# A change to a kernel

A Trainium2 kernel in raw Bass. Each change is traced through the code before it is run; then its result is given, and at the end why.

## The inputs

From the reference program:

~~~python
kernel_name = 'mk_decoder_postln_d2_seqx_r4_aec3b8'
~~~

The reference program's inputs, by name, type and shape:

~~~text
x: float32 [32, 128, 256]
ctx_1024: float32 [32, 128, 256]
mask_BxS2_bk0: bool [32, 128]
L0_attn_a_param: float32 [256]
L0_attn_w_in: float32 [8, 32, 32]
L0_attn_b_in: float32 [8, 32]
L0_attn_w_a: float32 [8, 32, 32]
L0_attn_b_a: float32 [8, 32]
L0_xattn_Wq: float32 [256, 256]
L0_xattn_Wk: float32 [256, 256]
L0_xattn_Wv: float32 [256, 256]
L0_ffn_wg: float32 [256, 8]
L0_ffn_w1: float32 [8, 256, 1024]
L0_ffn_b1: float32 [8, 1024]
L0_ffn_w2: float32 [8, 1024, 256]
L0_ffn_b2: float32 [8, 256]
L1_attn_wq: float32 [256, 2, 128]
L1_attn_wk: float32 [256, 2, 128]
L1_attn_wv: float32 [256, 2, 128]
L1_attn_wo: float32 [2, 128, 256]
L1_xattn_Wq: float32 [256, 256]
L1_xattn_bq: float32 [256]
L1_xattn_Wk: float32 [256, 256]
L1_xattn_bk: float32 [256]
L1_xattn_Wv: float32 [256, 256]
L1_xattn_bv: float32 [256]
L1_xattn_Wo: float32 [256, 256]
L1_xattn_bo: float32 [256]
L1_ffn_hasher_w: float32 [32, 256]
L1_ffn_keys: float32 [64, 32]
L1_ffn_values_down: float32 [64, 256, 32]
L1_ffn_values_up: float32 [64, 32, 256]
L1_ffn_scale: float32 [1]
~~~

## The kernel

This version passes the check below. Parts that the changes do not touch are left out, as marked.

~~~python
from contextlib import ExitStack
import numpy as np
import concourse.bass as bass
from concourse import mybir
F32 = mybir.dt.float32
BF16 = mybir.dt.bfloat16
F32R = mybir.dt.float32r
I32 = mybir.dt.int32
U8 = mybir.dt.uint8
ALU = mybir.AluOpType
ACT = mybir.ActivationFunctionType
AX = mybir.AxisListType.X
P = 128
B, S, D = 32, 128, 256
NC_ = D // P
UB = 2
T = UB * S
UNITS = B // UB
# ... lines 19 to 25 left out
GAMMA, THETA, SCALE_BASE = 0.96875, 10000.0, 512.0
# ... lines 27 to 29 left out
def constants():
# ... lines 31 to 34 left out
    scale = (scale_vec[None, :] ** (pos / f(SCALE_BASE))[:, None]).astype(f)
# ... lines 36 to 104 left out
class Unit:
    def __init__(self, i, c, m=2):
        self.i, self.c, self.m = i, c, m
        self.fixed = isinstance(i, int)
    @property
    def n(self):
        return self.c if self.fixed else self.i * self.m + self.c
    def div(self, k):
        return self.c // k if self.fixed else self.i * (self.m // k) + self.c // k
    @property
    def p(self):
        return self.c % 2
    def back(self, k):
        return Unit(self.i, self.c - k, self.m)
    def at(self, k, count):
        u = self.back(k)
        return u if not u.fixed or 0 <= u.n < count else None
# ... lines 122 to 131 left out
def done(eng, sem, u, per=1):
    if u.fixed and u.n < 0:
        return
    eng.wait_ge(sem, (u.n + 1) * per)
def landed(eng, sems, u, per=1):
    if u.fixed and u.n < 0:
        return
    eng.wait_ge(sems[u.p], (u.div(2) + 1) * (16 * per))
# ... lines 140 to 143 left out
def decoder(nc, a, where, out):
    ctx = ExitStack()
    with ctx:
# ... lines 147 to 155 left out
        def bank(k):
            return psum[:, k, :]
# ... lines 158 to 173 left out
        def table(name):
            at, n = where[name]
            return const[:, at:at + n]
# ... lines 177 to 181 left out
        w.update({n: sb(n, [P, NC_, D]) for n in ("L1_xattn_Wq", "L1_xattn_Wo")})
# ... lines 183 to 185 left out
        VEC_ROWS = 10 + E0 * HID0 // P
        vec_rows = sb("vec_rows", [VEC_ROWS, P])
        vec = sb("vec", [P, VEC_ROWS])
        V_A, V_BIN, V_BQ, V_BK, V_B1 = 0, 2, 6, 8, 10
# ... lines 190 to 193 left out
        kb_par = sb("kb_par", [P, 2, NC_])
        bv2_b = sb("bv2_b", [P, UB * D])
        bo_b = sb("bo_b", [P, D])
# ... lines 197 to 199 left out
        arena_x = Arena(nc, -(-nc.sbuf_base // 32) * 32, sb("arena_x", [P, ARENA_X]), ARENA_X)
# ... lines 201 to 203 left out
        mask_key = sb("mask_key", [P, B])
# ... lines 205 to 301 left out
        def setup_scalar(act):
# ... lines 303 to 306 left out
            nc.scalar.activation(sp_tmp[:, 0, :], vec[:, V_A:V_A + 2], ACT.Abs).then_inc(s_act_setup, 1)
            act.wait_ge(s_act_setup, 1)
            nc.scalar.activation(sp_tmp[:, 1, :], sp_tmp[:, 0, :], ACT.Exp, scale=-1.0).then_inc(s_act_setup, 1)
            act.wait_ge(s_act_setup, 2)
            nc.scalar.activation(sp_tmp[:, 2, :], sp_tmp[:, 1, :], ACT.Ln, bias=1.0).then_inc(s_act_setup, 1)
# ... lines 312 to 317 left out
        def setup_vector(dve):
# ... lines 319 to 321 left out
            nc.vector.tensor_copy(vec[:, :], bank(7)[:, 0:VEC_ROWS]).then_inc(s_vec, 1)
            dve.wait_ge(s_vec, 1)
            nc.vector.tensor_scalar(hgate_b[:, :], vec[:, V_BIN:V_BIN + 4], 0.5, None, ALU.mult).then_inc(s_setup, 1)
# ... lines 325 to 327 left out
            nc.vector.tensor_copy(mask_key[:, :], bank(6)[:, 0:B]).then_inc(s_mask, 1)
# ... lines 329 to 337 left out
        def setup_tables(dve):
            dve.wait_ge(s_tables, 16)
            nc.vector.tensor_scalar(kb_par[:, 0, :], vec[:, V_BK:V_BK + 2], table("even_heads"), None,
                                    ALU.mult).then_inc(s_setup, 1)
            nc.vector.tensor_scalar(kb_par[:, 1, :], vec[:, V_BK:V_BK + 2], table("odd_heads"), None,
                                    ALU.mult).then_inc(s_setup, 1)
            nc.vector.tensor_copy(causal_bf[:, :], table("causal")).then_inc(s_setup, 1)
# ... lines 345 to 380 left out
        def to_feature(dst, src):
            for c in range(NC_):
                for b in range(UB):
                    ins = nc.tensor.transpose(dst[:, c * T + b * S:c * T + (b + 1) * S],
                                              src[:, b, c * P:(c + 1) * P], ident)
            return ins
        def project_features(dst, name, src):
            for m in range(NC_):
                for c in range(NC_):
                    ins = nc.tensor.matmul(dst[:, m * T:(m + 1) * T], w[name][:, c, m * P:(m + 1) * P],
                                           src[:, c, :], start=(c == 0), stop=(c == NC_ - 1))
            return ins
# ... lines 393 to 398 left out
        def chunks(ap):
            return ap.rearrange("p (c t) -> p c t", c=NC_)
# ... lines 401 to 414 left out
        def carry(pool, k):
            nc.gpsimd.tensor_tensor(pool_cell[:, k:k + 1], pool_cell[:, 7:8], pool_cell[:, 7:8], ALU.add)
# ... lines 417 to 473 left out
        def a_tensor(pe):
# ... lines 475 to 483 left out
            def step(t):
# ... lines 485 to 515 left out
                if u4:
# ... lines 517 to 520 left out
                    project(bank(5), "L0_xattn_Wk", A["cF"][:, u4.p], par=True).then_inc(a_k, 1)
# ... lines 522 to 528 left out
                if u4:
                    done(pe, a_x1F, u4)
                    done(pe, a_qp, u4.back(1), 2)
                    project(bank(4), "L0_xattn_Wq", A["x1F"][:, u4.p], par=True).then_inc(a_q, 1)
                if u6:
                    done(pe, a_x2, u6)
                    done(pe, a_x2F, u6.back(1))
                    to_feature(bank(0), A["x2"][:, u6.p]).then_inc(aT_x2, 1)
                if u3:
                    done(pe, a_x1, u3)
                    to_feature(bank(1), A["x1"][:, u3.p]).then_inc(aT_x1, 1)
# ... lines 540 to 557 left out
                if u3:
# ... lines 559 to 561 left out
                    to_feature(bank(3), A["cx"][:, u3.p]).then_inc(aT_c, 1)
                if u0:
                    landed(pe, a_in, u0)
                    done(pe, a_thx, u0.back(1))
                    to_feature(bank(2), A["x"][:, u0.p]).then_inc(aT_x, 1)
# ... lines 567 to 572 left out
        def a_scalar(act):
            act.wait_ge(s_setup, N_DECAY)
            act.wait_ge(a_init, 2)
            def step(t):
                u0, u1, u2, u3, u4, u6 = (t.at(k, UNITS) for k in (0, 1, 2, 3, 4, 6))
                if u2:
                    done(act, a_min, u2)
                    done(act, a_mg, u2.back(2))
                    nc.scalar.activation(A["m"][:, u2.p], A["a"][:, u2.p], ACT.Square, scale=0.5).then_inc(a_sq, 1)
                    done(act, a_sq, u2)
                    nc.scalar.activation(A["m"][:, u2.p], A["m"][:, u2.p], ACT.Sqrt, bias=0.25,
                                         scale=-1.0).then_inc(a_rt, 1)
                if u1:
                    done(act, a_gate, u1)
                    for c in range(NC_):
                        ins = nc.scalar.activation(A["tha"][:, u1.p, c, :], bank(3)[:, c * T:(c + 1) * T], ACT.Tanh,
                                                   bias=hgate_b[:, 2 + c:3 + c], scale=0.5)
                    ins.then_inc(a_tha, 1)
                    done(act, a_g1, u1.back(2))
                    for c in range(NC_):
                        ins = nc.scalar.activation(A["thx"][:, u1.p, c, :], bank(2)[:, c * T:(c + 1) * T], ACT.Tanh,
                                                   bias=hgate_b[:, c:c + 1], scale=0.5)
# ... lines 595 to 598 left out
                    for c in range(NC_):
                        ins = nc.scalar.activation(A["a"][:, u1.p, c, :], A["tha"][:, u1.p, c, :], ACT.Exp,
                                                   bias=ndecay[:, c:c + 1], scale=ndecay[:, c:c + 1])
                    ins.then_inc(a_dec, 1)
                    done(act, a_u, u1.back(2))
                    for c in range(NC_):
                        ins = nc.scalar.activation(seq(A["inv"][:, u1.p, c, :])[:, :, 1:S],
                                                   seq(A["tha"][:, u1.p, c, :])[:, :, 0:S - 1], ACT.Exp,
                                                   bias=pdecay[:, c:c + 1], scale=pdecay[:, c:c + 1])
                    ins.then_inc(a_inv, 1)
                if u6:
                    done(act, aT_x2, u6)
                    done(act, a_logit, u6.back(2))
                    nc.scalar.activation(A["x2F"][:, u6.p], chunks(bank(0)), ACT.Copy).then_inc(a_x2F, 1)
                if u3:
                    done(act, aT_x1, u3)
                    done(act, a_q, u3.back(2))
                    nc.scalar.activation(A["x1F"][:, u3.p], chunks(bank(1)), ACT.Copy).then_inc(a_x1F, 1)
                if u6:
                    done(act, a_logit, u6)
                    nc.scalar.activation(logits[:, bass.ds(u6.n * UB, UB), :],
                                         bank(7)[:, 256:256 + UB * E0].rearrange("p (b e) -> p b e", e=E0),
                                         ACT.Copy).then_inc(a_lg, 1)
                if u4:
                    done(act, a_v, u4)
                    done(act, a_ret, u4.back(2))
                    nc.scalar.activation(A["v"][:, u4.p], seqs(bank(6)), ACT.Copy).then_inc(a_vs, 1)
                if u3:
# ... lines 627 to 629 left out
                    nc.scalar.activation(A["cF"][:, u3.p], chunks(bank(3)), ACT.Copy).then_inc(a_cF, 1)
                if u0:
                    done(act, aT_x, u0)
                    done(act, a_r1, u0.back(2))
                    nc.scalar.activation(A["xF"][:, u0.p], chunks(bank(2)), ACT.Copy).then_inc(a_xF, 1)
# ... lines 635 to 851 left out
        def r_ranks(pe):
            pe.wait_ge(r_v, RV_ONEHOT)
            oh = R["oh"].rearrange("p c b e -> p (c b e)")
            nc.tensor.matmul(bank(0), table("before"), oh, start=True, stop=True)
            nc.tensor.matmul(bank(1), table("ones"), oh, start=True, stop=True).then_inc(r_rank, 1)
# ... lines 857 to 866 left out
        KV_FIRST = 9
# ... lines 868 to 890 left out
        def kv_scalar(act):
            def step(u):
                done(act, kv_p, u)
                landed4(act, kv_st, u.back(4))
                nc.scalar.activation(KV["kv"][:, u.c % 4, 0], bank(2 + 2 * u.p), ACT.Copy).then_inc(kv_s, 1)
                nc.scalar.activation(KV["kv"][:, u.c % 4, 1], bank(3 + 2 * u.p), ACT.Copy).then_inc(kv_s, 1)
            for n in range(KV_FIRST):
                step(Unit(0, n, 4))
        def r_sync(sp):
# ... lines 900 to 903 left out
            def step(t):
# ... lines 905 to 907 left out
                if u2:
                    done(sp, kv_s, u2, 2)
                    sp.dma_start(kv_d[u2.n], KV["kv"][:, u2.c % 4]).then_inc(kv_st[u2.c % 4], 16)
# ... lines 911 to 949 left out
        def m_gpsimd(pool):
# ... lines 951 to 953 left out
            for n in range(TILES):
                u = Unit(0, n)
                done(pool, m_T, u.back(2))
                for q in range(MS):
                    at = n * MS + q
                    nc.gpsimd.indirect_dma_start(
                        out=M["x"][:, u.p, q, :], out_offset=None, in_=x2_d.rearrange("b s d -> (b s) d"),
                        in_offset=bass.IndirectOffsetOnAxis(ap=slot_row[:, at:at + 1], axis=0),
# ... lines 962 to 973 left out
        def m_tensor(pe):
            pe.wait_ge(kv_s, 2 * KV_FIRST)
            def step(t):
# ... lines 977 to 996 left out
                if u0:
                    landed(pe, m_in, u0, MS)
# ... lines 999 to 1014 left out
        def m_scalar(act):
            def step(t):
                u = t.at(1, TILES)
                if u:
                    if u.c % 2 == 0:
                        act.wait_ge(m_b1, u.div(2) + 1)
                    for m in range(HC):
# ... lines 1022 to 1026 left out
                        nc.scalar.activation(M["hr"][:, m % 4, :], bank(2 + m % 4), ACT.Relu,
                                             bias=b1_e[:, (u.c // 2) % 2, m:m + 1]).then_inc(m_hs, 1)
                        if m == 0:
                            done(act, m_yp, u.back(1))
                        nc.scalar.activation(M["h"][:, 0, m, :], bank(2 + m % 4), ACT.Relu,
                                             bias=b1_e[:, (u.c // 2) % 2, m:m + 1]).then_inc(m_hh, 1)
                u0 = t.at(0, TILES)
                if u0:
                    done(act, m_T, u0)
                    done(act, m_hp, u0.back(2), HC)
                    for c in range(NC_):
                        nc.scalar.activation(M["xF"][:, u0.p, 0, c, :], bank(c), ACT.Copy).then_inc(m_xh, 1)
# ... lines 1039 to 1051 left out
        def m_vector(dve):
            def step(t):
                u = t.at(1, TILES)
                if u:
                    v = u.back(-2)
                    more = not (v.fixed and v.n >= TILES)
                    if u.c % 2 == 0:
                        done(dve, m_hs, u.back(3), HC)
                        nc.vector.tensor_scalar(b1_e[:, (u.c // 2) % 2, :],
                                                vec[:, bass.ds(u.div(2) * HC + V_B1, HC)], 0.0, None,
# ... lines 1062 to 1077 left out
                if u:
                    done(dve, m_yp, u)
                    landed(dve, m_st, u.back(2))
                    for k in range(2):
                        nc.vector.tensor_tensor(M["y"][:, u.p, 2 * k:2 * k + 2, :], seqs(bank(6 + k)),
                                                b2_b[:, bass.ds(u.div(2), 1), :].broadcast_to([P, 2, D]),
                                                ALU.add).then_inc(m_y, 1)
            for k in range(M_BEFORE, 2 * PIECES):
                split_piece(dve, Unit(0, 0), k // PIECES, k % PIECES)
# ... lines 1087 to 1098 left out
        C = {}
        for n in ("x2", "v", "x4"):
# ... lines 1101 to 1130 left out
        KV_REST = UNITS - KV_FIRST
        arena_x.reset(9216)
        KV["cF_rest"] = arena_x.take([P, KV_REST, NC_, T])
        arena_x.reset(13312)
        KV["kv_rest"] = arena_x.take([P, 4, 2, NC_ * T])
        kr_in, kr_st = [sem(f"kr_in_{k}") for k in range(KV_REST)], [sem(f"kr_st_{k}") for k in range(4)]
# ... lines 1137 to 1140 left out
        def kv_rest_tensor(pe):
            for k in range(KV_REST):
                pe.wait_ge(kr_in[k], 16)
                done(pe, kr_s, Unit(0, k - 2), 2)
                project_features(bank(4 + 2 * (k % 2)), "L1_xattn_Wk", KV["cF_rest"][:, k])
                project_rows(bank(5 + 2 * (k % 2)), "L1_xattn_Wv", KV["cF_rest"][:, k]).then_inc(kr_p, 1)
            pe.wait_ge(kr_s, 2 * KV_REST)
        def kv_rest_scalar(act):
            for k in range(KV_REST):
                act.wait_ge(kr_p, k + 1)
                landed4(act, kr_st, Unit(0, k - 4, 4))
                for j in range(2):
                    nc.scalar.activation(KV["kv_rest"][:, k % 4, j], bank(4 + 2 * (k % 2) + j),
                                         ACT.Copy).then_inc(kr_s, 1)
                act.wait_ge(kr_s, 2 * (k + 1))
                act.dma_start(kv_d[KV_FIRST + k], KV["kv_rest"][:, k % 4]).then_inc(kr_st[k % 4], 16)
        def c_sync(sp):
            def step(t):
                if t.fixed and t.n < 2:
                    for k in ((0, 1), range(2, KV_REST))[t.n]:
# ... lines 1161 to 1166 left out
                if u:
                    done(sp, c_x4, u)
                    sp.dma_start(x4_u[u.n], C["x4"][:, u.p]).then_inc(c_st[u.p], 16)
                if t.fixed and t.n == 0:
                    sp.dma_start(X["mask_u8"], a["mask"].rearrange("(a b) s -> a (b s)", a=1)
                                 .broadcast_to([P, B * S])).then_inc(x_mask_in, 16)
                if t.fixed and t.n == UNITS:
                    for k in range(4):
                        sp.wait_ge(kr_st[k], 16 * ((KV_REST + 3 - k) // 4))
                    for k in range(E_EARLY):
                        e_load(sp, Unit(0, k, 4))
# ... lines 1178 to 1190 left out
        def ln_result(act, u, src, dst, stats, sems):
            done(act, sems[2], u, 2)
            for b in range(UB):
                ins = nc.scalar.activation(dst[:, b, :], src[:, b, :], ACT.Identity, scale=stats[:, b, 8:9],
                                           bias=stats[:, b, 11:12])
            ins.then_inc(sems[3], 1)
        def c_gpsimd(pool):
# ... lines 1198 to 1200 left out
            def step(t):
# ... lines 1202 to 1204 left out
                if u:
                    landed(pool, c_y, u.back(2), 4)
                    nc.gpsimd.tensor_copy(c_idx_t[:, u.p], slot_g[:, :, bass.ds(u.n * UB, UB)]).then_inc(c_idx, 1)
                    done(pool, c_idx, u)
                    carry(pool, 2)
                    done(pool, c_mix, u.back(2), 2)
                    carry(pool, 3)
                    for k in range(TOP0):
                        for b in range(UB):
                            nc.gpsimd.indirect_dma_start(
                                out=C["y"][:, u.p, k, b, :], out_offset=None, in_=y_d,
                                in_offset=bass.IndirectOffsetOnAxis(ap=c_idx_t[:, u.p, k, b:b + 1], axis=0),
                                ).then_inc(c_y[u.p], 16)
                if u0:
                    root_and_shift(pool, u0, C_st3, ln3)
# ... lines 1220 to 1225 stand in the diff
        def c_tensor(pe):
            kv_rest_tensor(pe)
            def project(u, k, name, s_out, read):
                for r in read:
# ... lines 1230 to 1235 left out
            def step(t):
                u1, u2, u3 = (t.at(k, UNITS) for k in (2, 3, 4))
                if u1:
                    done(pe, c_x3, u1)
                    done(pe, c_x3F, u1.back(1))
                    to_feature(bank(0), C["x3"][:, u1.c % 4]).then_inc(c_x3T, 1)
# ... lines 1242 to 1250 left out
                if u2:
# ... lines 1252 to 1259 left out
                    for b in range(UB):
                        for h in range(H1):
                            n = b * H1 + h
                            ins = nc.tensor.matmul(bank(4)[:, n * S:(n + 1) * S],
                                                   C["q"][:, u2.p, h, b * S:(b + 1) * S],
# ... lines 1265 to 1270 stand in the diff
                    done(pe, c_pTs, u3)
                    done(pe, c_vs, u3)
                    done(pe, c_os, u3.back(1))
                    for b in range(UB):
# ... lines 1275 to 1286 left out
                if u3:
                    done(pe, c_r4, u3.back(1))
                    done(pe, c_os, u3)
                    for b in range(UB):
                        for h in range(H1):
# ... lines 1292 to 1297 stand in the diff
            def step(t):
                u0, u1, u2, u3, u4 = (t.at(k, UNITS) for k in (1, 2, 3, 4, 5))
                if u1:
                    done(act, c_x3T, u1)
                    done(act, c_v, u1.back(1))
                    nc.scalar.activation(C["x3F"], chunks(bank(0)), ACT.Copy).then_inc(c_x3F, 1)
                if u3:
                    done(act, c_pT, u3)
                    done(act, c_o, u3.back(1))
                    nc.scalar.activation(C["pT"], heads(bank(5)), ACT.Copy).then_inc(c_pTs, 1)
                if u4:
                    landed(act, c_st, u4.back(2))
                    ln_result(act, u4, C["r4"], C["x4"][:, u4.p], C_st4, ln4)
                if u1:
                    done(act, c_q, u1)
                    done(act, c_S, u1.back(2))
                    nc.scalar.activation(C["q"][64:P, u1.p], bank(1)[64:P, :].rearrange("p (h t) -> p h t", h=H1),
                                         ACT.Copy).then_inc(c_q2, 1)
                if u3:
                    done(act, c_o, u3)
                    done(act, c_wo, u3.back(1))
                    nc.scalar.activation(C["oF"], chunks(bank(6)), ACT.Copy).then_inc(c_os, 1)
                if u2:
                    done(act, c_sub, u2)
                    done(act, c_pT, u2.back(2))
                    done(act, c_sum, u2.back(2))
                    for n in range(UB * H1):
                        ins = nc.scalar.activation(C["e"][:, u2.p, n, :], heads(bank(4))[:, n, :], ACT.Exp,
# ... lines 1326 to 1331 stand in the diff
                    nc.scalar.activation(C["k"][64:P], bank(2)[64:P, :].rearrange("p (h t) -> p h t", h=H1),
                                         ACT.Copy).then_inc(c_k2, 1)
                if u0:
                    done(act, c_r4, u0.back(4))
                    ln_result(act, u0, C["r"], C["x3"][:, u0.c % 4], C_st3, ln3)
                if u2:
                    done(act, c_sum, u2)
                    for n in range(UB * H1):
                        ins = nc.scalar.activation(C["e"][:, u2.p, n, :], C["e"][:, u2.p, n, :], ACT.Copy,
                                                   scale=C["rec"][:, n:n + 1])
                    ins.then_inc(c_p, 1)
                if u1:
# ... lines 1344 to 1351 stand in the diff
                def tb(name, lo, hi):
                    return table(name)[lo:hi, None, :].broadcast_to([hi - lo, UB * H1, S])
                nc.vector.tensor_tensor(d3[0:64], s3[0:64], tb("rope_cos", 0, 64), ALU.mult)
                nc.vector.tensor_tensor(t3[0:32], s3[32:64], tb("rope_sin", 32, 64), ALU.mult)
                nc.vector.tensor_tensor(t3[32:64], s3[0:32], tb("rope_sin", 0, 32), ALU.mult).then_inc(s_t, 1)
            def mix(u, k):
                for b in range(UB):
                    ins = nc.vector.scalar_tensor_tensor(
                        C["r"][:, b, :], C["y"][:, u.p, k, b, :], gates[:, k, bass.ds(u.n * UB + b, 1)],
                        C["x2"][:, u.p, b, :] if k == 0 else C["r"][:, b, :], ALU.mult, ALU.add)
                ins.then_inc(c_mix, 1)
            def step(t):
# ... lines 1364 to 1372 left out
                if u0:
                    landed(dve, c_in, u0)
                    landed(dve, c_y, u0, 4)
# ... lines 1376 to 1396 left out
                    done(dve, c_S, u1.back(1))
                    done(dve, c_kr, u1.back(1))
                    rope_products(bank(2), C["k"], C["t2k"], c_kt)
                if u2:
                    done(dve, c_ex, u2)
                    done(dve, c_p, u2.back(1))
                    nc.vector.reciprocal(C["rec"], C["sum"][:, u2.p]).then_inc(c_sum, 1)
            pipelined(dve, UNITS, C_LAG, step, unroll=4)
        add("sync", c_sync)
        add("gpsimd", c_gpsimd)
        add("tensor", c_tensor)
        add("scalar", c_scalar)
        add("vector", c_vector)
        arena_x.reset()
        VW = 2 * HD
        X = {}
        X["x4"] = arena_x.take([P, 2, UB, D])
        X["kv"] = arena_x.take([P, 2, 2, NC_ * T])
        X["x4F"] = arena_x.take([P, NC_, T])
        X["mask_u8"] = arena_x.take([P, B * S // 4]).bitcast(U8)
        X["q"] = arena_x.take([P, 4, NC_, T])
        X["k"] = arena_x.take([P, 2, 2, NC_ * T])
        X["mask"] = arena_x.take([P, T]).bitcast(BF16).rearrange("p (u t) -> p u t", u=2)
        X["mask_key"] = arena_x.take([P, 2, UB])
# ... lines 1421 to 1423 left out
        X["xb"] = arena_x.take([P, 4, UB, D])
# ... lines 1425 to 1431 left out
        x_mask_in, x_mask, x_mkey = sem("x_mask_in"), sem("x_mask"), sem("x_mkey")
        X_st = sb("X_st", [P, UB, 10])
        x_in, x_st = sem2("x_in"), sem2("x_st")
        x_xT, x_q, x_S, x_mxT, x_less, x_pv, x_wo = (
            sem("x_" + n) for n in ("xT", "q", "S", "mxT", "less", "pv", "wo"))
        x_xF, x_qs, x_ks, x_ex, x_mT = (
            sem("x_" + n) for n in ("xF", "qs", "ks", "ex", "mT"))
        x_vs, x_mx, x_rec, x_at, x_r, x_xb, x_one = (
            sem("x_" + n) for n in ("vs", "mx", "rec", "at", "r", "xb", "one"))
# ... lines 1441 to 1443 left out
        def seq_done(eng, s, u, b, per=1, k=None):
            if u.fixed and u.n < 0:
                return
            if b < 0:
                u, b = u.back(1), b + 2
                if u.fixed and u.n < 0:
                    return
            eng.wait_ge(s, u.n * (2 * per) + (b * per + (per if k is None else k)))
        E_EARLY = 2
        def e_load(sp, u):
            done(sp, x_xb, u.back(2))
            done(sp, x_xT, u.back(2))
            landed(sp, c_st, u)
            sp.dma_start(X["x4"][:, u.p], x4_u[u.n]).then_inc(x_in[u.p], 16)
            done(sp, x_ks, u.back(2), 4)
            done(sp, x_vs, u.back(2))
            sp.dma_start(X["kv"][:, u.p], kv_d[u.n]).then_inc(x_in[u.p], 16)
# ... lines 1461 to 1463 left out
        def e_sync(sp):
            def step(t):
# ... lines 1466 to 1475 left out
                if t.fixed and t.n == UNITS - 1:
                    d_load(sp, Unit(0, 0, 4))
                    d_load(sp, Unit(0, 1, 4))
            pipelined(sp, UNITS, E_LAG, step, unroll=4, peel=4, tail=E_TAIL)
            e_store(sp, Unit(0, UNITS - 2, 4))
# ... lines 1481 to 1512 stand in the diff
        D0, D1 = Unit(0, 0, 4), Unit(0, 1, 4)
        def e_tensor(pe):
            for part in (c_os, c_ex, c_pTs):
                pe.wait_ge(part, UNITS)
            pe.wait_ge(x_one, 6)
            def scores_and_less(sc, less):
                if less:
                    v, vb, half = less
                    seq_done(pe, x_mT, v, vb)
                    seq_done(pe, x_ex, v, vb, 2, 1) if half else seq_done(pe, x_ex, v, vb - 1, 2)
                    less_quads = (2 * half, 2 * half + 1)
                if sc:
                    u, b, part = sc
                    seq_done(pe, x_mx, u, b - 1, 2, part + 1)
                    if part:
                        seq_done(pe, x_mT, u, b - 1)
                    for quad in (2 * part, 2 * part + 1):
                        row = slice(32 * quad, 32 * quad + 1)
                        nc.tensor.matmul(bank(quad), mask_one[row, :],
                                         X["mask"][row, u.p, None, b * S:(b + 1) * S].broadcast_to([1, 4, S]),
# ... lines 1533 to 1539 left out
                for c in range(NC_):
# ... lines 1541 to 1547 left out
                    if less:
                        for par in range(2):
                            j = 2 * c + par
                            for quad in less_quads:
                                rows = slice(32 * quad, 32 * quad + 32)
                                ins = nc.tensor.matmul(bank(4 + quad % 2)[:, j * S:(j + 1) * S],
                                                       X["k"][rows, v.p, par, c * T + vb * S:c * T + (vb + 1) * S],
                                                       X["q"][rows, v.c % 4, c, vb * S:(vb + 1) * S],
                                                       start=False, stop=(j == 3), skip_group_check=True)
                if sc:
                    got.then_inc(x_S, 1)
                if less:
                    ins.then_inc(x_less, 1)
            def turn_max(u, b):
                seq_done(pe, x_mx, u, b, 2)
                nc.tensor.transpose(bank(3)[:, 0:P], X["mx"][:, b, :], ident).then_inc(x_mxT, 1)
            def values(u, b):
                seq_done(pe, x_ex, u, b, 2)
                seq_done(pe, x_at, u, b - 1)
                for c in range(NC_):
                    for par in range(2):
                        for kind in range(2):
                            for quad in range(4):
                                at = (4 * quad + 2 * c + par) * S
                                left = (X["v"][:, u.p, b, 8 * c + 2 * quad + par, :], X["half"][:, par, :])[kind]
                                ins = nc.tensor.matmul(
                                    bank(7)[32 * quad:32 * quad + 32, (kind * NC_ + c) * S:(kind * NC_ + c + 1) * S],
# ... lines 1575 to 1587 stand in the diff
                if u1:
                    done(pe, x_qs, u1)
                    done(pe, x_ks, u1, 4)
# ... lines 1591 to 1598 stand in the diff
                    d_turn(pe, D0, 6)
                scores_and_less(u1 and (u1, 0, 1), u2 and (u2, 1, 0))
                if u2 and not u1:
                    seq_done(pe, x_mx, u2, 1, 2)
                    d_similar(pe, D0)
# ... lines 1604 to 1610 left out
                else:
                    if u2:
                        seq_done(pe, x_mT, u2, 1)
# ... lines 1614 to 1617 left out
                if u3:
                    if u0:
                        done(pe, x_qs, u0)
                    else:
                        done(pe, d_hF, D0)
                        done(pe, x_r, u3.back(1))
# ... lines 1624 to 1627 left out
                if u2 and not u1:
                    d_weights_turn(pe, D0)
                    d_similar(pe, D1)
                if un:
# ... lines 1632 to 1638 stand in the diff
        def e_scalar(act):
            def exps(u, b, half):
                seq_done(act, x_less, u, b, 2, half + 1)
                seq_done(act, x_pv, u.back(1), b)
                nc.scalar.activation(X["eT"][:, b, half * 1024:(half + 1) * 1024].rearrange("p (q n) -> p q n", q=2),
                                     psum[:, 4:6, :], ACT.Exp, scale=HD ** -0.5,
                                     bias=X["mask_key"][:, u.p, b:b + 1]).then_inc(x_ex, 1)
            def less_rows(u, b):
# ... lines 1647 to 1668 stand in the diff
                    exps(u2, 1, 0)
                if u2 and not u1:
                    d_take_similar(act, D0)
                if u1 and not u0:
# ... lines 1673 to 1677 left out
                if u2 and not u1:
                    d_take_turned(act, D1, 0)
                    d_exp(act, D0)
                    d_high_x5(act, D0)
# ... lines 1682 to 1701 stand in the diff
        def e_residual(dve, u):
            done(dve, x_wo, u)
            done(dve, x_xb, u)
            done(dve, x_x5, u.back(1))
            nc.vector.tensor_tensor(X["r"], seqs(bank(6)), X["xb"][:, u.c % 4], ALU.add).then_inc(x_r, 1)
            done(dve, x_r, u)
            ln_stats(dve, u, X["r"], X_st, ln5)
# ... lines 1709 to 1715 stand in the diff
            for par in range(2):
# ... lines 1717 to 1722 stand in the diff
                seq_done(dve, x_mxT, u.back(1), b)
                quads_ = slice(2 * part, 2 * part + 2)
                nc.vector.tensor_reduce(X["mx"][:, b, :].rearrange("p (q j) -> p q j", q=4)[:, quads_, 0:4],
                                        psum[:, quads_, :].rearrange("p q (k s) -> p q k s", s=S), AX, ALU.max,
                                        negate=True).then_inc(x_mx, 1)
            def normalise(u, b):
                seq_done(dve, x_pv, u, b)
                seq_done(dve, x_at, u, b - 1)
                nc.vector.reciprocal(X["rec"], bank(7)[:, D:2 * D].rearrange("p (c s) -> p c s", c=NC_))\
                    .then_inc(x_rec, 1)
                seq_done(dve, x_rec, u, b)
# ... lines 1734 to 1736 left out
            def step(t):
# ... lines 1738 to 1761 left out
                if u0:
                    landed(dve, x_in, u0, 2)
                    seq_done(dve, x_pv, u0.back(2), 1)
                    for par in range(2):
                        ins = nc.vector.tensor_tensor(
                            X["v"][:, u0.p].rearrange("p b (i k) o -> p (b i) k o", k=2)[:, :, par,
                                                                                       par * HD:(par + 1) * HD],
                            X["kv"][:, u0.p, 1].rearrange("p (i k d) -> p i k d", k=2, d=HD)[:, :, par, :],
                            bv2_b[:, :].rearrange("p (i k d) -> p i k d", k=2, d=HD)[:, :, par, :], ALU.add)
# ... lines 1771 to 1786 left out
        add("vector", e_vector)
# ... lines 1788 to 1835 left out
        def slice_done(eng, s, u, k):
            if k < 0:
                u, k = u.back(1), k + SL
            seq_done(eng, s, u, k // 4, 4, k % 4 + 1)
# ... lines 1840 to 1854 left out
        def d_load(sp, u):
            landed(sp, d_st, u.back(4))
            landed(sp, x_st, u)
# ... lines 1858 to 1872 left out
        def d_sync(sp):
            def step(t):
# ... lines 1875 to 1877 left out
                if t.fixed and t.n == 2:
                    e_store(sp, Unit(0, UNITS - 1, 4))
# ... lines 1880 to 1887 left out
        def d_gpsimd(pool):
            def step(t):
                u2, u3 = t.at(2, UNITS), t.at(3, UNITS)
                for s in range(SL):
# ... lines 1892 to 1896 left out
                    if s == 1 and t.fixed and t.n == 2:
                        rstd(pool, Unit(0, UNITS - 1, 4), X_st, ln5)
# ... lines 1899 to 1901 left out
        def d_turn(pe, u, k):
            landed(pe, d_in, u)
            done(pe, d_xF, u.back(1))
            to_feature(bank(k), K["x5"][:, u.c % 4]).then_inc(d_xT, 1)
# ... lines 1906 to 1929 left out
        def d_tensor(pe):
# ... lines 1931 to 1933 left out
            def up(u, s):
                slice_done(pe, d_gl, u, s)
                if u.fixed and u.n == 0 and s == 0:
                    pe.wait_ge(x_r, UNITS)
                if u.fixed and u.n == 1 and s == 0:
                    seq_done(pe, x_at, Unit(0, UNITS - 1), 1)
# ... lines 1940 to 1947 left out
            def step(t):
                u0, u1, u2, u3 = (t.at(k, UNITS) for k in range(4))
                for s in range(SL):
                    if u2:
# ... lines 1952 to 1954 left out
                        if u2.fixed and u2.n == 0 and s == 2:
                            seq_done(pe, x_ex, Unit(0, UNITS - 1), 1, 2)
# ... lines 1957 to 1970 left out
                    if s == 1 and t.fixed and t.n == 2:
                        e_output(pe, Unit(0, UNITS - 1, 4))
# ... lines 1973 to 1981 left out
        def d_take_turned(act, u, k):
# ... lines 1983 to 1985 left out
            nc.scalar.activation(K["x5F"][:, u.p], chunks(bank(k)), ACT.Copy).then_inc(d_xF, 1)
        def d_take_hash(act, u, k):
            done(act, d_h, u)
            done(act, d_sim, u.back(1))
            nc.scalar.activation(K["hF"], bank(k)[0:PD, 0:T], ACT.Copy).then_inc(d_hF, 1)
        def d_take_similar(act, u):
            done(act, d_sim, u)
            done(act, d_top, u.back(1), N_TOP)
            nc.scalar.activation(K["sim"], bank(1)[:, T:T + UB * NE1].rearrange("p (b e) -> p b e", b=UB),
                                 ACT.Copy).then_inc(d_sims, 1)
# ... lines 1996 to 1998 left out
        def d_high_x5(act, u):
            done(act, d_xF, u)
            slice_done(act, d_z, u.back(2), SL - 1)
            nc.scalar.activation(K["x5P"][:, u.p, 0], K["x5F"][:, u.p], ACT.Copy).then_inc(d_xh, 1)
        def d_take_weights(act, u):
            done(act, d_wTp, u)
            done(act, d_wst, u.back(1), 32)
            nc.scalar.activation(K["wT"], bank(1)[:, T + S:T + 2 * S], ACT.Copy).then_inc(d_wT, 1)
        def d_scalar(act):
            def high(u, s):
                slice_done(act, d_g, u, s)
                slice_done(act, d_up, u, s - 4)
                nc.scalar.activation(K["gP"][:, s % 4, 0], K["g"][:, s % 2], ACT.Copy).then_inc(d_gh, 1)
            def step(t):
                u0, u1, u2 = t.at(0, UNITS), t.at(1, UNITS), t.at(2, UNITS)
                for s in range(SL):
                    if u2:
                        slice_done(act, d_z, u2, s)
                        slice_done(act, d_t, u2, s - 2)
                        nc.scalar.activation(K["th"][:, s % 2], bank(2 + s % 4).rearrange("p (k t) -> p k t", k=2),
                                             ACT.Tanh,
                                             scale=0.5).then_inc(d_th, 1)
# ... lines 2021 to 2131 left out
def kernel(**inputs):
# ... lines 2133 to 2135 left out
    table, where = constants()
# ... lines 2137 to 2151 left out
~~~

## The check

Each version is built for the chip and then run in the instruction-level simulator with its race detector on. The run must end, and the outputs must be finite and agree with the reference within bounds. A version can fail by a data race, a semaphore race, a deadlock, NaN or inf, wrong values, a read of memory that it has not written, or a refusal by the build. The simulator fills memory that was never written with NaN and refuses most reads of bytes that still belong to an earlier tile.

## Change 1, to the kernel above

~~~diff
--- before.py
+++ after.py
@@ -1220,6 +1220,8 @@
                 if u1:
                     rope_sum(u1, C["q"][:, u1.p], C["t2q"], c_qt, c_qr)
                     rope_sum(u1, C["k"], C["t2k"], c_kt, c_kr)
+                if t.fixed and t.n == UNITS + 3:
+                    e_prepare(pool, Unit(0, 0, 4))
             pipelined(pool, UNITS, C_LAG, step, unroll=4)
         def heads(ap):
             return ap.rearrange("p (n s) -> p n s", s=S)
@@ -1265,6 +1267,8 @@
                                                    C["k"][:, h, b * S:(b + 1) * S], start=False,
                                                    stop=(n == UB * H1 - 1), skip_group_check=True)
                     ins.then_inc(c_S, 1)
+                if t.fixed and t.n == UNITS + 2:
+                    e_turn(pe, Unit(0, 0, 4), 0)
                 if u1:
                     project(u1, 2, "L1_attn_wk", c_k, (c_kt, c_k2))
                 if u3:
@@ -1292,6 +1296,8 @@
                             ins = nc.tensor.matmul(bank(7)[:, b * D:(b + 1) * D], C["oF"][:, h, b * S:(b + 1) * S],
                                                    w["L1_attn_wo"][:, h, :], start=(h == 0), stop=(h == H1 - 1))
                     ins.then_inc(c_wo, 1)
+                if t.fixed and t.n == UNITS + 2:
+                    e_query(pe, Unit(0, 0, 4), 1)
             pipelined(pe, UNITS, C_LAG, step, unroll=4)
         def c_scalar(act):
             kv_rest_scalar(act)
@@ -1326,6 +1332,8 @@
                                                    scale=1.0 / P, bias=C["less"][:, n:n + 1],
                                                    accum_out=C["sum"][:, u2.p, n:n + 1])
                     ins.then_inc(c_ex, 1)
+                if t.fixed and t.n == UNITS + 2:
+                    e_take_turned(act, Unit(0, 0, 4), 0)
                 if u1:
                     done(act, c_k, u1)
                     done(act, c_S, u1.back(1))
@@ -1344,8 +1352,13 @@
                     done(act, c_v, u1)
                     done(act, c_o, u1.back(2))
                     nc.scalar.activation(C["v"][:, u1.p], seqs(bank(3)), ACT.Copy).then_inc(c_vs, 1)
+                if t.fixed and t.n == UNITS + 2:
+                    e_take_query(act, Unit(0, 0, 4), 1)
+                if t.fixed and t.n == UNITS + 3:
+                    e_keys(act, Unit(0, 0, 4))
             pipelined(act, UNITS, C_LAG, step, unroll=4)
         def c_vector(dve):
+            e_constants(dve)
             def rope_products(src, dst, t2, s_t):
                 s3 = heads(src)
                 d3, t3 = heads(dst.rearrange("p h t -> p (h t)")), heads(t2.rearrange("p h t -> p (h t)"))
@@ -1481,32 +1494,60 @@
             for part, per in ((x_ks, 4), (x_vs, 1), (x_q, 1), (x_mask, 1), (x_xb, 1)):
                 sp.wait_ge(part, UNITS * per)
             d_spread(sp, Unit(0, 0, 4), None)
+        def e_prepare(pool, u):
+            landed(pool, x_in, u, 2)
+            done(pool, x_r, u.back(4))
+            for b in range(UB):
+                ins = nc.gpsimd.tensor_tensor(X["xb"][:, u.c % 4, b, :], X["x4"][:, u.p, b, :], bo_b[:, :],
+                                              ALU.add)
+            ins.then_inc(x_xb, 1)
+            if u.fixed and u.n == 0:
+                pool.wait_ge(x_mask_in, 16)
+            seq_done(pool, x_S, u.back(2), 1, 2)
+            done(pool, x_mkey, u.back(1))
+            carry(pool, 4)
+            nc.gpsimd.tensor_copy(X["mask"][:, u.p, :],
+                                  X["mask_u8"][:, bass.ds(u.n * T, T)]).then_inc(x_mask, 1)
+            seq_done(pool, x_ex, u.back(2), 1, 2)
+            done(pool, x_mask, u)
+            carry(pool, 5)
+            nc.gpsimd.tensor_copy(X["mask_key"][:, u.p, :],
+                                  mask_key[:, bass.ds(u.n * UB, UB)]).then_inc(x_mkey, 1)
         def e_gpsimd(pool):
             def step(t):
                 u = t.at(0, UNITS)
                 if u:
-                    landed(pool, x_in, u, 2)
-                    done(pool, x_r, u.back(4))
-                    for b in range(UB):
-                        ins = nc.gpsimd.tensor_tensor(X["xb"][:, u.c % 4, b, :], X["x4"][:, u.p, b, :], bo_b[:, :],
-                                                      ALU.add)
-                    ins.then_inc(x_xb, 1)
-                    if t.fixed and t.n == 0:
-                        pool.wait_ge(x_mask_in, 16)
-                    seq_done(pool, x_S, u.back(2), 1, 2)
-                    done(pool, x_mkey, u.back(1))
-                    carry(pool, 4)
-                    nc.gpsimd.tensor_copy(X["mask"][:, u.p, :],
-                                          X["mask_u8"][:, bass.ds(u.n * T, T)]).then_inc(x_mask, 1)
-                    seq_done(pool, x_ex, u.back(2), 1, 2)
-                    done(pool, x_mask, u)
-                    carry(pool, 5)
-                    nc.gpsimd.tensor_copy(X["mask_key"][:, u.p, :],
-                                          mask_key[:, bass.ds(u.n * UB, UB)]).then_inc(x_mkey, 1)
+                    if not (u.fixed and u.n == 0):
+                        e_prepare(pool, u)
                 u = t.at(3, UNITS)
                 if u:
                     rstd(pool, u, X_st, ln5)
             pipelined(pool, UNITS, E_LAG, step, unroll=4, peel=4, tail=E_TAIL)
+        def e_turn(pe, u, k):
+            landed(pe, x_in, u, 2)
+            to_feature(bank(k), X["x4"][:, u.p]).then_inc(x_xT, 1)
+        def e_query(pe, u, k):
+            done(pe, x_xF, u)
+            project_features(bank(k), "L1_xattn_Wq", X["x4F"]).then_inc(x_q, 1)
+        def e_take_turned(act, u, k):
+            done(act, x_xT, u)
+            done(act, x_q, u.back(1))
+            nc.scalar.activation(X["x4F"], chunks(bank(k)), ACT.Copy).then_inc(x_xF, 1)
+        def e_take_query(act, u, k):
+            done(act, x_q, u)
+            for c in range(NC_):
+                ins = nc.scalar.activation(X["q"][:, u.c % 4, c, :], bank(k)[:, c * T:(c + 1) * T],
+                                           ACT.Identity, bias=vec[:, V_BQ + c:V_BQ + c + 1])
+            ins.then_inc(x_qs, 1)
+        def e_keys(act, u):
+            landed(act, x_in, u, 2)
+            seq_done(act, x_less, u.back(2), 1, 2)
+            for par, name in enumerate(("even_heads", "odd_heads")):
+                for c in range(NC_):
+                    nc.scalar.activation(X["k"][:, u.p, par, c * T:(c + 1) * T],
+                                         X["kv"][:, u.p, 0, c * T:(c + 1) * T], ACT.Identity,
+                                         bias=kb_par[:, par, c:c + 1],
+                                         scale=table(name)).then_inc(x_ks, 1)
         def e_output(pe, u):
             seq_done(pe, x_at, u, 1)
             project_rows(bank(6), "L1_xattn_Wo", X["aF"][:, u.p]).then_inc(x_wo, 1)
@@ -1575,13 +1616,8 @@
                                     left, X["eT"][:, b, at:at + S],
                                     start=(c == par == kind == 0), stop=(c == par == kind == 1), skip_group_check=True)
                 ins.then_inc(x_pv, 1)
-            def turn_input(u):
-                landed(pe, x_in, u, 2)
-                to_feature(bank(6), X["x4"][:, u.p]).then_inc(x_xT, 1)
             def step(t):
                 un, u0, u1, u2, u3 = (t.at(k, UNITS) for k in range(-1, 4))
-                if t.fixed and t.n == 0:
-                    turn_input(u0)
                 if t.fixed and t.n == 1:
                     for part in (c_x3F, c_qr, c_kr, c_q2, c_k2, c_vs, c_r4):
                         pe.wait_ge(part, UNITS)
@@ -1591,8 +1627,8 @@
                     done(pe, x_mask, u1)
                 scores_and_less(u1 and (u1, 0, 0), u2 and (u2, 0, 1))
                 if u0:
-                    done(pe, x_xF, u0)
-                    project_features(bank(6), "L1_xattn_Wq", X["x4F"]).then_inc(x_q, 1)
+                    if not (u0.fixed and u0.n == 0):
+                        e_query(pe, u0, 6)
                 elif u1:
                     done(pe, x_r, u3.back(1))
                     done(pe, x_qs, u1)
@@ -1632,7 +1668,7 @@
                     done(pe, x_qs, u0)
                     if u3:
                         done(pe, x_r, u3)
-                    turn_input(un)
+                    e_turn(pe, un, 6)
                 if u1:
                     turn_max(u1, 1)
             pipelined(pe, UNITS, E_LAG, step, unroll=4, peel=4, tail=E_TAIL)
@@ -1647,22 +1683,13 @@
                 seq_done(act, x_mxT, u, b)
                 seq_done(act, x_less, u.back(1), b, 2)
                 nc.scalar.activation(X["mT"][:, b, :], bank(3)[:, 0:P], ACT.Copy).then_inc(x_mT, 1)
-            def take_turned(u):
-                done(act, x_xT, u)
-                done(act, x_q, u.back(1))
-                nc.scalar.activation(X["x4F"], chunks(bank(6)), ACT.Copy).then_inc(x_xF, 1)
             def step(t):
                 un, u0, u1, u2 = (t.at(k, UNITS) for k in range(-1, 3))
-                if t.fixed and t.n == 0:
-                    take_turned(u0)
                 if u2:
                     exps(u2, 0, 1)
                 if u0:
-                    done(act, x_q, u0)
-                    for c in range(NC_):
-                        ins = nc.scalar.activation(X["q"][:, u0.c % 4, c, :], bank(6)[:, c * T:(c + 1) * T],
-                                                   ACT.Identity, bias=vec[:, V_BQ + c:V_BQ + c + 1])
-                    ins.then_inc(x_qs, 1)
+                    if not (u0.fixed and u0.n == 0):
+                        e_take_query(act, u0, 6)
                 elif u1:
                     d_take_turned(act, D0, 6)
                 if u2:
@@ -1682,20 +1709,13 @@
                     d_take_hash(act, D1, 1)
                     d_take_weights(act, D0)
                     d_take_similar(act, D1)
-                if u0:
-                    landed(act, x_in, u0, 2)
-                    seq_done(act, x_less, u0.back(2), 1, 2)
-                    for par, name in enumerate(("even_heads", "odd_heads")):
-                        for c in range(NC_):
-                            nc.scalar.activation(X["k"][:, u0.p, par, c * T:(c + 1) * T],
-                                                 X["kv"][:, u0.p, 0, c * T:(c + 1) * T], ACT.Identity,
-                                                 bias=kb_par[:, par, c:c + 1],
-                                                 scale=table(name)).then_inc(x_ks, 1)
+                if u0 and not (u0.fixed and u0.n == 0):
+                    e_keys(act, u0)
                 if u1:
                     done(act, x_mkey, u1)
                     exps(u1, 0, 0)
                 if un:
-                    take_turned(un)
+                    e_take_turned(act, un, 6)
                 if u1:
                     less_rows(u1, 1)
             pipelined(act, UNITS, E_LAG, step, unroll=4, peel=4, tail=E_TAIL)
@@ -1709,7 +1729,7 @@
         def e_result(dve, u):
             landed(dve, x_st, u.back(2))
             ln_apply(dve, u, X["r"], X["x5"][:, u.p], X_st, ln5)
-        def e_vector(dve):
+        def e_constants(dve):
             nc.vector.memset(X["v"].rearrange("p a b h o -> p (a b h o)"), 0.0).then_inc(x_one, 1)
             nc.vector.memset(X["half"].rearrange("p a o -> p (a o)"), 0.0).then_inc(x_one, 1)
             dve.wait_ge(x_one, 2)
@@ -1717,6 +1737,7 @@
                 nc.vector.memset(X["half"][:, par, par * HD:(par + 1) * HD], 1.0).then_inc(x_one, 1)
             nc.vector.memset(X["mx"].rearrange("p b o -> p (b o)"), 0.0).then_inc(x_one, 1)
             nc.vector.tensor_copy(X["pick"], table("pick")[:, :, None].broadcast_to([P, 4, P])).then_inc(x_one, 1)
+        def e_vector(dve):
             dve.wait_ge(x_one, 6)
             def less_max(u, b, part):
                 seq_done(dve, x_S, u, b, 2, part + 1)
~~~

### Trace

1. Hunks in diff order.
- c_gpsimd: at `t.n == UNITS + 3`, `e_prepare(pool, Unit(0, 0, 4))`. Touches X xb, mask, mask_key; increments x_xb, x_mask, x_mkey.
- c_tensor: at UNITS + 2, `e_turn(..., 0)` writes bank 0 (x_xT), then `e_query(..., 1)` writes bank 1 (x_q).
- c_scalar: at UNITS + 2, `e_take_turned(..., 0)` (X x4F, x_xF) and `e_take_query(..., 1)` (X q, x_qs). At UNITS + 3, `e_keys` (X k, x_ks).
- c_vector: `e_constants(dve)` as its first statement. Writes X v, half, mx, pick; six increments of x_one.
- New helpers e_prepare, e_turn, e_query, e_take_turned, e_take_query and e_keys. The e-phase bodies skip unit 0.
- e_vector is split: the memsets move out and `dve.wait_ge(x_one, 6)` stays.

2. Early input loads. c_sync at `t.n == UNITS` waits all kr_st and runs e_load for k below `E_EARLY` = 2. For unit 0, `done(sp, x_xb, u.back(2))` has n = -2 and returns; `landed(sp, c_st, u)` waits for 16 on the x4 store of unit 0. Two DMAs follow on x_in[0]. `landed(pe, x_in, u, 2)` wants (0+1)*32 = 32, so both must be complete. e_turn therefore reads landed x4, and e_keys reads landed kv. Closed.

3. Does t reach UNITS + 3 = 19 in C? c_scalar has u4 = t.at(5), so unit 15 needs t = 20. The helper objects are fixed units, and `t.fixed and t.n == UNITS` already occurs in c_sync. The body of `pipelined` is left out, but the printed lags need trips 18 and 19.

4. Bank 0 at t = 18. The last C transpose into it is unit 15 at t = 17, drained by ACT into C["x3F"] with c_x3F. Does PE know of that drain before e_turn? At t = 18 PE has issued the scores of unit 15, which need q and k projected from x3F; those waits stand in left-out lines 1242 to 1259, but the q and k values used there can only derive from x3F. ACT's order is also x3F for unit 15 (t = 17), then C["q"] upper half, with c_q2. The new write comes after that chain as far as it is printed.

5. Bank 1 at t = 18. The last q projection is unit 15 at t = 17. Its readers are ACT (c_q2) and DVE rope products (c_qt, then pool c_qr). The scores of unit 15 at t = 18 read C["q"], which both produced, and stand before e_query in PE order. e_query also has `done(pe, x_xF, u)`: x_xF = 1 from e_take_turned.

6. Cycle question at t = 18. PE: pT transposes(14), scores(15), e_turn, value work(14), wo(14), e_query. ACT: pTs(14), x4(13), oF(14), exp(15), e_take_turned, softmax copy(15), e_take_query. e_take_turned needs only x_xT = 1, which precedes PE's wait for c_pTs(14), already issued earlier on ACT. oF(14) on ACT waits c_o(14), which PE issues after e_turn; e_turn waits only on x_in. The softmax copy waits for DVE's c_sum, which waits for c_ex. e_take_query needs x_q = 1, which follows wo(14). No cycle.

7. Counts in E. x_xT, x_xF, x_q, x_qs each get one increment for unit 0 in C, and for x_q and x_qs `if not (u0.fixed and u0.n == 0)` removes it from E. PE's `turn_input(u0)` at t = 0 is deleted with `take_turned(u0)`. Totals are unchanged. e_prepare's mask read is preceded by `pool.wait_ge(x_mask_in, 16)`, since its unit is fixed with n = 0. Closed.

8. x_one. The first two memsets are followed by `dve.wait_ge(x_one, 2)`, then two half writes, mx and pick make 6. e_tensor and e_vector wait 6. Closed.

9. Where do those constants live, and who uses the bytes at the start of C? Arena offsets in fp32 elements per partition, counted from `arena_x.reset()`:
- x4 [2,2,256] 0 to 1024; kv [2,2,512] to 3072; x4F [2,256] to 3584; mask_u8 32*128/4 = 1024 to 4608.
- q [4,2,256] to 6656; k [2,2,512] to 8704; mask 256 to 8960; mask_key 4 to 8964.
- Lines 1421 to 1423 are left out, then xb (2048), then seven more left-out lines.
On the other side, `arena_x.reset(9216)` places cF_rest [KV_REST, 2, 256] with KV_REST = 16 - 9 = 7: 3584 elements, 9216 to 12800. `arena_x.reset(13312)` places kv_rest [4, 2, 512]: 4096 elements, 13312 to 17408.

10. Size of X["v"]. The index `X["v"][:, u.p, b, 8 * c + 2 * quad + par, :]` gives 2 buffers, 2 sequences and 16 heads. VW = 2*HD; 16 heads over D = 256 give HD = 16, so VW = 32. That is 2*2*16*32 = 2048 fp32 elements, or 1024 slots if bf16. Only 252 are free below 9216, and 512 between 12800 and 13312. A v taken next after mask_key covers about 8964 to 11012 (9988 if bf16), on top of cF_rest. The exact line is left out, but v clears both kv_rest areas only if it starts at or above 17408.

11. Ordering of that memset. cF_rest is loaded by SP at C's trips t = 0 (k = 0, 1) and t = 1 (k = 2 to 6), with kr_in. PE reads it in kv_rest_tensor as `KV["cF_rest"][:, k]` after `pe.wait_ge(kr_in[k], 16)`. DVE's first instruction in c_vector is now the memset of X["v"], with no wait on kr_in, kr_p or kr_st. Nothing printed makes SP or PE wait on x_one before those accesses; the first PE wait on x_one is in e_tensor. Engines are independent processors ordered only by semaphores, as the Trainium skill's architecture page says. The memset can hit cF_rest during its DMA write or PE's read.

12. Was it safe before? DVE reached the memset after all of c_vector. Its C work depends on PE matmuls issued after `kv_rest_tensor(pe)`, whose last line waits `kr_s, 2 * KV_REST`. So reads of cF_rest were complete. The move drops this implicit wait. mx, pick and half may carry the same risk, depending on where left-out lines place them, and so may any constant that reaches 13312 to 17408, where ACT writes kv_rest and DMAs read it.

13. Other moved accesses. xb at t = 19 sits far after SP's kr_st waits, which x_in carries to Pool, so an overlap with cF_rest or kv_rest is ordered there. q, k, x4F and mask lie below 9216, outside both areas. These close.

14. Weighing. Banks, counts and the engine cycle all close. The open fault is the memset at the start of C over bytes that arithmetic places under cF_rest unless left-out lines put v very high. The race detector would meet it early in C, before any wrong value reaches an output. Expected: a data race between the DVE memset and the cF_rest load or PE read.

Verdict before the run: it fails with a data race (chance of passing: 22 in 100).

### Result

The version read memory that it had not written, or went out of bounds.

~~~text
RuntimeError: Attempt to read data for sbuf tensor arena_x (id: 22) accessed memory that's potentially conflicting with
  - x_pick_6470 (line 96, 
~~~

## Trying a fix

Steps 11 and 12 found this: `x_pick` is the last write of `e_constants(dve)`, now the first call in `c_vector`, and `arena_x` also holds `cF_rest` and `kv_rest`. The message is cut and names no reader. The call belongs after the C steps, restoring the old order.

~~~diff
--- before.py
+++ after.py
@@ -1359,5 +1359,4 @@
             pipelined(act, UNITS, C_LAG, step, unroll=4)
         def c_vector(dve):
-            e_constants(dve)
             def rope_products(src, dst, t2, s_t):
                 s3 = heads(src)
@@ -1416,4 +1415,5 @@
                     nc.vector.reciprocal(C["rec"], C["sum"][:, u2.p]).then_inc(c_sum, 1)
             pipelined(dve, UNITS, C_LAG, step, unroll=4)
+            e_constants(dve)
         add("sync", c_sync)
         add("gpsimd", c_gpsimd)
~~~

The constants again follow every DVE instruction of phase C, as before the change, so the waits that protected them apply again. `x_one` still reaches 6, and the waits for 6 stand in phase E, so no cycle arises. The early work on unit 0 stays. The remaining risk is that its writes to `q`, `k`, `x4F` or `mask` at trips 18 and 19 touch C tiles placed in left-out lines, a fault the first one could have hidden. Chance of passing: 84 in 100.

The patched version passed the check.

The run confirms that the early call was the fault and that nothing it hid fails the check; the patched version was not run on a chip. The patch cures the fault by putting the constants back behind DVE's whole C work. It gives up their early fill, while the early work on unit 0 stays. An earlier call inside `c_vector`, behind waits for `kr_s` and all four `kr_st`, would cover both kv areas.

## Why change 1 failed

A tile's bytes may pass to a later tile only once the last access to the earlier one is ordered before the new write. The message reports a read of `arena_x` bytes that conflict with `x_pick`, and the Trainium skill's architecture overview orders engines only by semaphores. Before the change, the constants came behind all of DVE's C work. That work also put PE's reads of cF_rest and ACT's copies into kv_rest before them, through PE's wait `2 * KV_REST` on `kr_s`. Which earlier tile the refused read belongs to is not printed, and neither are the lines that place `v` and `pick`. If they lie over cF_rest or kv_rest, as steps 9 to 12 infer, a chip could project overwritten features or store overwritten keys and values; a C tile placed in left-out lines is not excluded.

The trace in hindsight. Steps 9 to 12 reached the unordered early write, and step 12 included pick and kv_rest. Step 14 went wrong: "Expected: a data race between the DVE memset and the cF_rest load or PE read". It assumed that the race detector speaks first and never weighed the other check, which refuses a read of bytes that another tile has taken. The check's own text lists that refusal. Step 14 also named only the memset, while the message, cut after its first entry, names pick, which a `tensor_copy` writes.

Step 12 says what protected the old place only through `pe.wait_ge(kr_s, 2 * KV_REST)`. That covers PE's reads and ACT's copies, not the last four kv_rest store DMAs, whose completion only `kr_st` reports. The patched version prints no DVE wait on `kr_st` either, but there those stores are ordered through other engines: SP waits for all `kr_st` before the early input loads, PE waits for their `x_in` in e_turn and issues `c_o`(14) after it, ACT waits for that before exp(15), and DVE waits for its `c_ex`. Step 4 closed bank 0 on an inference about left-out waits rather than on a printed line; the run of the patched version reported nothing there.

To carry over. When an initialisation of a later phase's tiles moves earlier in a reused arena, compare their offsets with every tile still in use there and, where they overlap, require that its last read or write, DMAs included, is ordered before the new write. Where such an overwrite is unordered, consider the refused read of another tile's bytes as well as the race as the first report.
